# A change to a kernel

A Trainium2 kernel in raw Bass. Each change is traced through the code before it is run; then its result is given, and at the end why.

## The inputs

From the reference program:

~~~python
kernel_name = 'mk_flamingo_gated_d1_seqx_r4_c2dca7'
~~~

The reference program's inputs, by name, type and shape:

~~~text
x: float32 [32, 256, 256]
ctx_768: float32 [32, 77, 192]
g_xattn: float32 [1]
g_ffn: float32 [1]
L0_xattn_Wq: float32 [256, 512]
L0_xattn_Wk: float32 [192, 512]
L0_xattn_Wv: float32 [192, 512]
L0_xattn_Wout: float32 [512, 256]
L0_xattn_bout: float32 [256]
L0_ffn_Wg: float32 [16, 256]
L0_ffn_W1: float32 [16, 256, 256]
L0_ffn_W2: float32 [16, 128, 256]
L0_ffn_Ws1: float32 [256, 512]
L0_ffn_Ws2: float32 [256, 256]
~~~

## The kernel

This version passes the check below. Parts that the changes do not touch are left out, as marked.

~~~python
from contextlib import ExitStack
from itertools import islice
import concourse.bass as bass
from concourse import mybir
ALU = mybir.AluOpType
ACT = mybir.ActivationFunctionType
AX = mybir.AxisListType
F32 = mybir.dt.float32
F32R = mybir.dt.float32r
BF16 = mybir.dt.bfloat16
I32 = mybir.dt.int32
P = 128
B, N, D = 32, 256, 256
CK, CD = 77, 192
# ... lines 15 to 21 left out
GB = 4
GROUPS = B // GB
GK = GB * CK
# ... lines 25 to 38 left out
MPAR = DC * GB * HK
KP = 96
def wait(eng, sem, value):
    if not isinstance(value, int) or value > 0:
        eng.wait_ge(sem, value)
def f32(ap):
    return ap.bitcast(F32)
def products(nc, out, pairs, start=True, stop=True):
    last = None
    for n, (lh, ll, rh, rl) in enumerate(pairs):
        nc.tensor.matmul(out, lh, rh, start=start and n == 0, stop=False)
        nc.tensor.matmul(out, lh, rl, start=False, stop=False)
        last = nc.tensor.matmul(out, ll, rh, start=False, stop=stop and n == len(pairs) - 1)
    return last
def stacked(nc, out, lh, ll, both):
    nc.tensor.matmul(out, lh, both, start=False, stop=False)
    return nc.tensor.matmul(out, ll, both, start=False, stop=True)
class Common:
    pass
def allocator(nc, ctx):
    def sb(name, shape, dt=F32):
        return ctx.enter_context(nc.sbuf_tensor(name, shape, dt))
    def ps(name, shape):
        return ctx.enter_context(nc.psum_tensor(name, shape, F32))
    def sem(name):
        return ctx.enter_context(nc.semaphore(name))
    return sb, ps, sem
def rstd_steps(nc, v, stats, mean, rstd, var, chain, root_ready, root_done):
# ... lines 67 to 73 left out
    link(nc.vector.tensor_scalar(mean, mean, 0.5, None, ALU.mult))
    link(nc.vector.tensor_tensor(rstd, mean, me, ALU.subtract))
    link(nc.vector.tensor_tensor(rstd, rstd, rstd, ALU.mult))
    link(nc.vector.scalar_tensor_tensor(rstd, stats[:, :, 2], 1.0 / D, rstd, ALU.mult, ALU.add))
    link(nc.vector.scalar_tensor_tensor(rstd, stats[:, :, 5], 1.0 / D, rstd, ALU.mult, ALU.add))
# ... lines 79 to 82 left out
    link(nc.vector.tensor_tensor(var, var, rstd, ALU.mult))
    link(nc.vector.tensor_tensor(var, var, rstd, ALU.mult))
    link(nc.vector.tensor_scalar(var, var, -0.5, 1.5, ALU.mult, ALU.add))
    link(nc.vector.tensor_tensor(rstd, rstd, var, ALU.mult))
SEED = 0x5F3759DF
LN_STEPS = 6 + 2 + 3 * 4
def rstd_on_gpsimd(nc, pool, stats, rstd, var, work, chain, before):
# ... lines 90 to 96 left out
    link(g.tensor_tensor(work, work, work, ALU.mult))
    link(g.tensor_scalar(work, work, 0.25, LN_EPS, ALU.mult, ALU.add))
    link(g.tensor_tensor(var, stats[:, :, 2], stats[:, :, 5], ALU.add))
    link(g.tensor_scalar(var, var, 1.0 / D, None, ALU.mult))
    link(g.tensor_tensor(var, var, work, ALU.add))
    link(g.tensor_scalar(rstd.bitcast(I32), var.bitcast(I32), -0.5, float(SEED), ALU.mult, ALU.add))
    link(g.tensor_scalar(var, var, -0.5, None, ALU.mult))
    for _ in range(3):
        link(g.tensor_tensor(work, rstd, rstd, ALU.mult))
        link(g.tensor_tensor(work, work, var, ALU.mult))
        link(g.tensor_scalar(work, work, 1.5, None, ALU.add))
        link(g.tensor_tensor(rstd, rstd, work, ALU.mult))
def attention_tensors(nc, c, ctx):
    a = Common()
    sb, ps, sem = allocator(nc, ctx)
    a.ctx_raw = sb("ctx_raw", [P, 2, GK])
    a.ctxM = [sb("ctxM_hi", [P, 2, GK], F32R), sb("ctxM_lo", [P, GK], F32R)]
    a.kT = [sb(f"kT_{s}", [P, GK], F32R) for s in ("hi", "lo")]
# ... lines 115 to 117 left out
    a.xT = [[sb(f"xT{i}_{s}", [P, DC, N], F32R) for s in ("hi", "lo")] for i in range(2)]
    a.x_tok = [sb(f"x_tok{i}", [P, 2, D]) for i in range(2)]
    a.x_ahead = [sb(f"x_ahead{i}", [P, 2, D]) for i in range(2)]
    a.stats1 = sb("stats1", [P, TILES * 6])
    a.M = [sb(f"M_{s}", [P, 2 * MPAR], F32R) for s in ("hi", "lo")]
    a.PT = [sb(f"PT_{s}", [KP, H, N], F32R) for s in ("hi", "lo")]
    a.V = [sb(f"V_{s}", [KP, 4, 4, DH], F32R) for s in ("hi", "lo")]
    a.ps_proj = [ps(f"ps_proj{i}", [P, 512]) for i in range(2)]
# ... lines 126 to 128 left out
    a.x_in = [sem(f"x_in{i}") for i in range(2)]
    a.ahead_in = [sem(f"ahead_in{i}") for i in range(2)]
    a.ctx_hi, a.ctx_split = sem("ctx_hi"), sem("ctx_split")
    a.ctx_first, a.cb_first = sem("ctx_first"), sem("cb_first")
    a.x_hi, a.x_split, a.cb_split = sem("x_hi"), sem("x_split"), sem("cb_split")
    a.K_done, a.K_hi, a.K_lo = sem("K_done"), sem("K_hi"), sem("K_lo")
    a.M_done, a.M_hi, a.M_lo = sem("M_done"), sem("M_hi"), sem("M_lo")
    return a
def load_group(sp, c, a, g):
    sp.dma_start(a.ctx_raw[:, 0, :], c.ctxT[0:P, bass.ds(g * GK, GK)]).then_inc(a.ctx_in, 16)
    for first in (0, CD - P):
        sp.dma_start(a.ctx_raw[first:first + CD - P, 1, :], c.ctxT[P:CD, bass.ds(g * GK, GK)]).then_inc(a.ctx_in, 16)
def load_x_side(sp, c, a, b, par):
# ... lines 142 to 144 left out
    for first in (0, CD - P):
        sp.dma_start(a.ctxb_raw[par][first:first + CD - P, 1, :], c.ctxT[P:CD, bass.ds(b * CK, CK)]
                     ).then_inc(a.ctxb_in[par], 16)
def load_x(sp, c, a, b, par):
    sp.dma_start(a.x_tok[par][:, :, :], c.x[bass.ds(b * N, N), :].rearrange("(i p) d -> p i d", p=P)
                 ).then_inc(a.x_in[par], 16)
def load_x_ahead(sp, c, a, b, par):
    sp.dma_start(a.x_ahead[par][:, :, :], c.x[bass.ds((b + 2 * GB) * N, N), :].rearrange("(i p) d -> p i d", p=P)
                 ).then_inc(a.ahead_in[par], 16)
def high(nc, out, source, done):
    nc.scalar.activation(out, source, ACT.Copy).then_inc(done, 1)
def low(nc, lo, hi, source, done):
    nc.vector.tensor_tensor(lo, source, f32(hi), ALU.subtract).then_inc(done, 1)
def high_group(nc, act, a, g):
    act.wait_ge(a.ctx_in, 48 * (g + 1))
    wait(act, a.K_done, 4 * g)
    high(nc, a.ctxM[0][:, :, :], a.ctx_raw[:, :, :], a.ctx_hi)
def split_group(nc, pool, a, g):
    pool.wait_ge(a.ctx_hi, g + 1)
    nc.gpsimd.tensor_tensor(a.ctxM[1][:, :], a.ctx_raw[:, 0, :], f32(a.ctxM[0][:, 0, :]),
                            ALU.subtract).then_inc(a.ctx_first, 1)
    pool.wait_ge(a.ctx_first, g + 1)
    nc.gpsimd.tensor_tensor(a.ctxM[0][CD - P:P, 1, :], a.ctx_raw[CD - P:P, 1, :],
                            f32(a.ctxM[0][CD - P:P, 1, :]), ALU.subtract).then_inc(a.ctx_split, 1)
    pool.wait_ge(a.ctx_split, g + 1)
def high_batch(nc, act, a, b_half, par):
    act.wait_ge(a.xT_in[par], 16 * (b_half + 1))
    high(nc, a.xT[par][0][:, :, :], a.xT_raw[par][:, :, :], a.x_hi)
    act.wait_ge(a.ctxb_in[par], 48 * (b_half + 1))
    high(nc, a.ctxb[par][0][:, :, :], a.ctxb_raw[par][:, :, :], a.x_hi)
def split_batch(nc, pool, a, b, par):
    pool.wait_ge(a.x_hi, 2 * b + 2)
    nc.gpsimd.tensor_tensor(a.xT[par][1][:, :, :], a.xT_raw[par][:, :, :], f32(a.xT[par][0][:, :, :]),
                            ALU.subtract).then_inc(a.x_split, 1)
    nc.gpsimd.tensor_tensor(a.ctxb[par][1][:, :], a.ctxb_raw[par][:, 0, :],
                            f32(a.ctxb[par][0][:, 0, :]), ALU.subtract).then_inc(a.cb_first, 1)
    pool.wait_ge(a.cb_first, b + 1)
# ... lines 182 to 199 stand in the diff
    high(nc, a.kT[0][:, :], a.ps_proj[1][:, 0:GK], a.K_hi)
def low_K(nc, v, a, n):
    v.wait_ge(a.K_hi, n + 1)
    low(nc, a.kT[1][:, :], a.kT[0][:, :], a.ps_proj[1][:, 0:GK], a.K_lo)
def M_out(a, s, parity, cc, h):
    region = a.M[s][:, bass.ds(parity * MPAR + cc * GB * HK, GB * HK)]
    return region.rearrange("p (b x) -> p b x", b=GB)[:, :, h * CK:(h + 1) * CK]
def M_bank(a, cc):
    return a.ps_proj[cc][:, 0:GK].rearrange("p (b k) -> p b k", b=GB)
def high_M(nc, act, a, n, parity, pair, k):
    act.wait_ge(a.M_done, 4 * n + k + 1)
    high(nc, M_out(a, 0, parity, k % 2, 2 * pair + k // 2), M_bank(a, k % 2), a.M_hi)
def low_M(nc, v, a, n, parity, pair, k):
    v.wait_ge(a.M_hi, 4 * n + k + 1)
# ... lines 214 to 223 stand in the diff
        xs = [sb(f"xs{i}", [P, 4, D]) for i in range(XB)]
        qmean = sb("qmean", [P, 4])
        stats = a.stats1[:, :].rearrange("p (t s) -> p t s", s=6)
        gates = sb("gates", [P, 2])
        wq_in, wk_in, wvo_in, gates_in = sem("wq_in"), sem("wk_in"), sem("wvo_in"), sem("gates_in")
        x_in = [sem(f"pre_x_in{i}") for i in range(XB)]
        stats_done, first_in = sem("stats_done"), sem("first_in")
        qmean_done, qmean_scaled, centred = sem("qmean_done"), sem("qmean_scaled"), sem("centred")
        wk_hi_done, wk_lo_done, wq_hi_done, wq_lo_done = (
# ... lines 233 to 266 stand in the diff
            def _(pool):
                for w in (c.wq_hi, c.wq_lo):
                    nc.gpsimd.memset(f32(w[:, :, :]), 0.0).then_inc(zeroed, 1)
                pool.wait_ge(wk_hi_done, 1)
                nc.gpsimd.tensor_tensor(c.wk_lo[:, :, :], wk_raw[:, :, :], f32(c.wk_hi[:, :, :]),
                                        ALU.subtract).then_inc(wk_lo_done, 1)
                split_group(nc, pool, a, 0)
                nc.gpsimd.memset(c.ident[:, :], 0.0).then_inc(ident_done, 1)
                pool.wait_ge(ident_done, 1)
                nc.gpsimd.affine_select(out=c.ident[:, :], in_=c.ident[:, :], compare_op=ALU.not_equal, fill=1.0,
                                        base=0, pattern=[[-1, P]], channel_multiplier=1).then_inc(ident_done, 1)
                for w in (*a.PT, *a.V):
                    nc.gpsimd.memset(f32(w[:]), 0.0).then_inc(zeroed, 1)
                nc.gpsimd.memset(c.blank[:, 0:2 * D], 0.0).then_inc(c.blank_made, 1)
                nc.gpsimd.memset(c.blank[:, 2 * D:2 * D + 2].bitcast(I32), FAR).then_inc(c.blank_made, 1)
                nc.gpsimd.memset(c.blank[:, 2 * D + 2:], 0.0).then_inc(c.blank_made, 1)
                pool.wait_ge(w_hi, 1)
                nc.gpsimd.tensor_tensor(c.wv_lo[:, :, :], wv_raw[:, :, :], f32(c.wv_hi[:, :, :]), ALU.subtract)
                pool.wait_ge(w_hi, 2)
                nc.gpsimd.tensor_tensor(c.wo_lo[:, :, :], wo_raw[:, :, :], f32(c.wo_hi[:, :, :]),
                                        ALU.subtract)
                split_group(nc, pool, a, 1)
                split_batch(nc, pool, a, 0, 0)
            @block.tensor
# ... lines 291 to 303 stand in the diff
                high(nc, c.wk_hi[:, :, :], wk_raw[:, :, :], wk_hi_done)
                high_group(nc, act, a, 0)
                act.wait_ge(zeroed, 2)
                act.wait_ge(centred, 4)
                for j in range(2):
# ... lines 309 to 327 stand in the diff
                nc.vector.tensor_reduce(qmean[:, :], wq_raw[:, :, :], AX.X, ALU.add).then_inc(qmean_done, 1)
                v.wait_ge(qmean_done, 1)
                nc.vector.tensor_scalar(qmean[:, :], qmean[:, :], 1.0 / D, None, ALU.mult).then_inc(qmean_scaled, 1)
                v.wait_ge(qmean_scaled, 1)
                for q in range(4):
                    nc.vector.tensor_scalar(wq_raw[:, q, :], wq_raw[:, q, :], qmean[:, q:q + 1], SCALE,
                                            ALU.subtract, ALU.mult).then_inc(centred, 1)
                for j in range(2):
                    v.wait_ge(wq_hi_done, j + 1)
                    low(nc, head_rows(c.wq_lo, j), head_rows(c.wq_hi, j), wq_raw[j * DH:(j + 1) * DH, :, :], wq_lo_done)
# ... lines 338 to 362 stand in the diff
        sb, ps, sem = allocator(nc, ctx)
        ctxb, xT, x_tok, M, PT, V = a.ctxb, a.xT, a.x_tok, a.M, a.PT, a.V
        x1_tok = [sb(f"x1_tok{i}", [P, 2, D]) for i in range(2)]
        prob = [sb(f"prob{i}", [P, HK]) for i in range(2)]
        row_max = [sb(f"row_max{i}", [P, H]) for i in range(2)]
        row_sum = [sb(f"row_sum{i}", [P, H]) for i in range(2)]
        OT = [sb(f"OT_{s}", [P, 4, N], F32R) for s in ("hi", "lo")]
        var1, work1 = sb("var1", [P, 4 * GB]), sb("work1", [P, 4 * GB])
        ps_proj = a.ps_proj
        ps_s = ps("ps_s", [P, 2, 512])
        ps_pt = [ps(f"ps_pt{i}", [P, 512]) for i in range(2)]
        ps_o = [ps(f"ps_o{i}", [P, 512]) for i in range(2)]
        x1_out = [sem(f"x1_out{i}") for i in range(2)]
        normed, biased = sem("normed"), sem("biased")
        score_done, V_done, PT_done, OT_done, out_done = (
            sem("score_done"), sem("V_done"), sem("PT_done"), sem("OT_done"), sem("out_done"))
        V_hi, PT_hi, OT_hi, exp_done = sem("V_hi"), sem("PT_hi"), sem("OT_hi"), sem("exp_done")
        V_lo, PT_lo, OT_lo = sem("V_lo"), sem("PT_lo"), sem("OT_lo")
        max_done, sub_done, sum_done, inv_done = sem("max_done"), sem("sub_done"), sem("sum_done"), sem("inv_done")
        x1_done, x1_stats = sem("x1_done"), sem("x1_stats")
        ahead_stats, rstd_chain, rstd_ready = sem("ahead_stats"), sem("rstd_chain"), sem("rstd_ready")
        def M_at(s, parity, cc, q, lo, size):
            return M[s][:, bass.ds(parity * MPAR + (cc * GB + q) * HK + lo, size)]
        def groups(eng, body):
            for g in range(GROUPS):
                body(g, g == 0, g == GROUPS - 1)
        def exists(g):
            return not isinstance(g, int) or g < GROUPS
        def makes_K(g, q):
            return exists(g + 1) and (q < GB - 1 or exists(g + 2))
        with nc.Block() as block:
            @block.sync
            def _(sp):
# ... lines 396 to 401 left out
                def body(g, first, last):
                    for q in range(GB):
                        b, par, nxt = GB * g + q, q % 2, (q + 1) % 2
                        if exists(g + 2):
                            wait(sp, ahead_stats, 2 * (b - 1))
                            load_x_ahead(sp, c, a, b, par)
                        if q == 0 and exists(g + 2):
                            sp.wait_ge(a.ctx_split, g + 2)
                            load_group(sp, c, a, g + 2)
                        if not (last and q >= GB - 2):
# ... lines 412 to 414 left out
                        if not (last and q == GB - 1):
                            wait(sp, x1_done, 2 * b)
# ... lines 417 to 428 left out
            def _(pool):
                def norm(b, i):
                    pool.wait_ge(inv_done, 2 * b + i + 1)
                    pr = prob[i][:, :].rearrange("p (h k) -> p h k", h=H)
                    nc.gpsimd.tensor_tensor(pr, pr, row_sum[i][:, :].unsqueeze(2).broadcast_to((P, H, CK)),
                                            ALU.mult).then_inc(normed, 1)
# ... lines 435 to 439 left out
                def body(g, first, last):
                    for q in range(GB):
                        b, par, nxt = GB * g + q, q % 2, (q + 1) % 2
                        if not (last and q == GB - 1):
                            split_batch(nc, pool, a, b + 1, nxt)
                        norm(b, 0)
                        if q == GB - 1 and exists(g + 2):
                            split_group(nc, pool, a, g + 2)
                        pool.wait_ge(a.x_in[par], 16 * (2 * g + q // 2 + 1))
                        xr = x_tok[par][:, :, :]
                        nc.gpsimd.tensor_tensor(xr, xr, c.bias[:, :].unsqueeze(1).broadcast_to((P, 2, D)),
                                                ALU.add).then_inc(biased, 1)
                        norm(b, 1)
                    if exists(g + 2):
                        pool.wait_ge(ahead_stats, 2 * GB * (g + 1))
                        rstd_of(2 * GB * (g + 2), 2 * GB, LN_STEPS * (g + 1))
                rstd_of(0, 4 * GB, 0)
                groups(pool, body)
            @block.tensor
            def _(pe):
                def scores(b, g, q, i):
                    wait(pe, sub_done, 2 * b + i)
                    xs = xT[q % 2]
                    for half in range(2):
                        last = products(nc, ps_s[:, half, 0:HALF], [
                            (xs[0][:, k, i * P:(i + 1) * P], xs[1][:, k, i * P:(i + 1) * P],
# ... lines 466 to 468 left out
                def attend_values(b):
                    pe.wait_ge(PT_lo, 4 * b + 4)
                    pe.wait_ge(V_lo, b + 1)
                    wait(pe, x1_done, 2 * b)
                    for k in range(2):
                        for pr in range(2):
                            pair = 2 * k + pr
                            last = products(nc, ps_o[k][:, pr * N:(pr + 1) * N], [
                                (V[0][:, pair, 2 * j:2 * j + 2, :].rearrange("p a e -> p (a e)"),
                                 V[1][:, pair, 2 * j:2 * j + 2, :].rearrange("p a e -> p (a e)"),
                                 PT[0][:, 2 * pair + j, :], PT[1][:, 2 * pair + j, :]) for j in range(2)])
                        last.then_inc(OT_done, 1)
                def project_out(b):
                    pe.wait_ge(OT_lo, 2 * b + 2)
                    for i in range(2):
                        products(nc, ps_o[i][:, 0:D], [
                            (OT[0][:, k, i * P:(i + 1) * P], OT[1][:, k, i * P:(i + 1) * P],
                             c.wo_hi[:, k, :], c.wo_lo[:, k, :]) for k in range(4)]).then_inc(out_done, 1)
                def make_V(b, par, m_units):
                    pe.wait_ge(a.cb_split, b + 1)
                    pe.wait_ge(a.M_lo, m_units)
                    out, hi = ps_proj[0][0:CK, :], ctxb[par][0]
                    products(nc, out, [(hi[:, 0, :], ctxb[par][1][:, :], c.wv_hi[:, 0, :], c.wv_lo[:, 0, :])],
                             stop=False)
                    nc.tensor.matmul(out, hi[:, 1, :], c.wv_hi[:, 1, :], start=False, stop=False)
                    nc.tensor.matmul(out, hi[:, 1, :], c.wv_lo[:, 1, :], start=False, stop=True).then_inc(V_done, 1)
                def transpose_probs(b, i):
                    pe.wait_ge(normed, 2 * b + i + 1)
                    for j in range(2):
                        wait(pe, PT_lo, 4 * b + 2 * i + j - 1)
                        for h in range(4):
                            lo = (4 * j + h) * CK
                            last = nc.tensor.transpose(ps_pt[j][0:CK, h * P:(h + 1) * P], prob[i][:, lo:lo + CK],
                                                       c.ident[:, :])
                        last.then_inc(PT_done, 1)
                def make_M_units(b, q, head):
                    for k in (2 * head, 2 * head + 1):
                        make_M(nc, pe, c, a, b + GB, q, k)
                def body(g, first, last):
                    for q in range(GB):
                        b = GB * g + q
                        pe.wait_ge(a.x_split, b + 1)
                        if q == 0:
                            pe.wait_ge(a.M_lo, 2 * H * (g + 1))
                        scores(b, g, q, 0)
                        if not last:
                            wait(pe, V_lo, 0 if first and q == 0 else b)
# ... lines 516 to 524 left out
                        if makes_K(g, q):
                            if q == GB - 1:
                                pe.wait_ge(a.ctx_split, g + 3)
                            make_K(nc, pe, c, a, b + GB + 1, (q + 1) % GB)
# ... lines 529 to 535 left out
            V_bank = ps_proj[0][0:CK, :].rearrange("p (a b e) -> p a b e", a=4, b=2)
# ... lines 537 to 545 left out
            def _(act):
# ... lines 547 to 550 left out
                def high_OT(b):
                    for k in range(2):
                        act.wait_ge(OT_done, 2 * b + k + 1)
                        high(nc, OT_out(0, k), OT_bank(k), OT_hi)
                def high_M_units(b, g, q, head):
                    for k in (2 * head, 2 * head + 1):
                        high_M(nc, act, a, b + GB, (g + 1) % 2, q, k)
                def high_PT(b, i):
                    for j in range(2):
                        act.wait_ge(PT_done, 4 * b + 2 * i + j + 1)
                        high(nc, PT_out(0, i, j), PT_bank(j), PT_hi)
                def body(g, first, last):
                    act.wait_ge(rstd_ready, 1 if first else g)
                    for q in range(GB):
                        b = GB * g + q
                        if not (last and q == GB - 1):
                            wait(act, score_done, 2 * b)
                            wait(act, V_done, b)
                            high_batch(nc, act, a, 2 * g + (q + 1) // 2, (q + 1) % 2)
                        if q == GB - 1 and exists(g + 2):
# ... lines 571 to 580 left out
                        if makes_K(g, q):
                            high_K(nc, act, a, b + GB + 1)
                        act.wait_ge(V_done, b + 1)
                        high(nc, V_out(0), V_bank, V_hi)
# ... lines 585 to 588 left out
            def _(v):
                S = ps_s[:, :, 0:HALF].rearrange("p a (h k) -> p a h k", h=4)
                def subtract_max(b, i):
# ... lines 592 to 595 left out
                    wait(v, PT_done, 4 * b + 2 * i - 2)
# ... lines 597 to 599 left out
                def sums(b, i):
                    v.wait_ge(exp_done, 2 * b + i + 1)
                    wait(v, normed, 2 * b + i - 1)
# ... lines 603 to 606 left out
                def low_OT(b, k):
                    v.wait_ge(OT_hi, 2 * b + k + 1)
                    low(nc, OT_out(1, k), OT_out(0, k), OT_bank(k), OT_lo)
                def residual(b, b_half, par):
                    v.wait_ge(biased, b + 1)
                    wait(v, x1_out[par], 16 * b_half)
# ... lines 613 to 619 left out
                def low_M_units(b, g, q, head):
                    for k in (2 * head, 2 * head + 1):
                        low_M(nc, v, a, b + GB, (g + 1) % 2, q, k)
                def low_PT(b, i):
                    for j in range(2):
                        v.wait_ge(PT_hi, 4 * b + 2 * i + j + 1)
                        low(nc, PT_out(1, i, j), PT_out(0, i, j), PT_bank(j), PT_lo)
                def stats_ahead(b, b_half, par, i):
                    v.wait_ge(a.ahead_in[par], 16 * (b_half + 1))
                    nc.vector.bn_stats(a.stats1[:, bass.ds((2 * (b + 2 * GB) + i) * 6, 6)],
                                       a.x_ahead[par][:, i, :]).then_inc(ahead_stats, 1)
                def body(g, first, last):
                    for q in range(GB):
                        b = GB * g + q
# ... lines 634 to 651 left out
                        if makes_K(g, q):
                            low_K(nc, v, a, b + GB + 1)
                        v.wait_ge(V_hi, b + 1)
                        low(nc, V_out(1), V_out(0), V_bank, V_lo)
# ... lines 656 to 661 left out
def mix(nc, c):
# ... lines 663 to 666 left out
    with ExitStack() as ctx:
        sb, ps, sem = allocator(nc, ctx)
        mean2, var2 = sb("mean2", [P, TILES]), sb("var2", [P, TILES])
        rstd2, shift2 = sb("rstd2", [P, TILES]), sb("shift2", [P, TILES])
        ws1 = [sb(f"ws1_{s}", [P, DC, 2 * HS], F32R) for s in ("hi", "lo")]
        ws2 = [sb(f"ws2_{s}", [P, 2, D], F32R) for s in ("hi", "lo")]
# ... lines 673 to 677 left out
        yT = [[sb(f"cyT{i}_{s}", [P, DC, 512], F32R) for s in ("hi", "lo")] for i in range(2)]
        a = [sb(f"ca{i}", [P, 512]) for i in range(2)]
        aT = [[sb(f"caT{i}_{s}", [P, 2, 512], F32R) for s in ("hi", "lo")] for i in range(2)]
        w_raw = [sb(f"w_raw{i}", [P, WHALF]) for i in range(NW)]
        after, ones = sb("after", [P, P], BF16), sb("ones", [P, P], BF16)
# ... lines 683 to 698 left out
        ps_y = [ps(f"ps_cy{i}", [P, 512]) for i in range(2)]
        ps_h = [ps(f"ps_ch{i}", [P, 512]) for i in range(3)]
        ps_o = [ps(f"ps_co{i}", [P, 2, D]) for i in range(2)]
        ps_r = ps("ps_r", [P, 512])
# ... lines 703 to 711 left out
        w_hi, w_lo = sem("expert_w_hi"), sem("expert_w_lo")
# ... lines 713 to 716 left out
        l_done, masked, gap_ready, tanh_done = sem("l_done"), sem("masked"), sem("gap_ready"), sem("tanh_done2")
# ... lines 718 to 728 left out
        with nc.Block() as block:
            @block.sync
            def _(sp):
                def load_weights(e):
                    wait(sp, w_lo, e - NW + 1)
# ... lines 734 to 737 left out
                def load_rows(G):
                    u = G % NX
                    wait(sp, scattered[u], 64 * (G // NX))
# ... lines 741 to 761 left out
            def _(pool):
# ... lines 763 to 788 left out
                def note(G):
                    wait(pool, scattered[G % NX], 64 * (G // NX))
                    g.tensor_copy(tail_of(G)[:, :, 0].bitcast(I32), tokens[:, 4 * G:4 * G + 4]).then_inc(noted, 1)
                def low_weights(e):
                    pool.wait_ge(w_hi, e + 1)
                    wait(pool, aT_lo, 2 * e)
# ... lines 795 to 813 left out
            def _(pe):
                def transpose_y(G):
                    pe.wait_ge(y_ready, G + 1)
                    wait(pe, yT_lo, 2 * G)
# ... lines 818 to 822 left out
                def score(G):
                    pe.wait_ge(yT_lo, 2 * G + 2)
                    wait(pe, counted, G)
                    hi, lo = yT[G % 2]
                    for i in range(4):
                        token, out = slice(i * P, (i + 1) * P), ps_l[:, i, :]
                        for k in range(DC):
                            nc.tensor.matmul(out, hi[:, k, token], wg[:, k, :], start=k == 0, stop=False)
                            last = nc.tensor.matmul(out[:, 0:E], lo[:, k, token], wg[:, k, 0:E], start=False,
                                                    stop=k == DC - 1)
                    last.then_inc(l_done, 1)
                def hidden(G, n):
                    r = G % 2
                    for half_, first, done in ((0, HS + n * P, g_done), (1, n * P, u_done)):
# ... lines 837 to 840 left out
                        products(nc, ps_h[j % 3][:, :], [
# ... lines 842 to 854 left out
                def down(G):
                    p = G % 2
                    pe.wait_ge(aT_lo, 2 * G + 2)
                    for b in range(2):
                        wait(pe, added, 2 * (G - 1) + b + 1)
                        for i in (2 * b, 2 * b + 1):
                            last = products(nc, ps_o[b][:, i % 2, :], [
# ... lines 862 to 890 left out
            def _(act):
                def high_yT(G):
                    wait(act, u_done, 2 * (G - 1))
                    wait(act, l_done, G - 1)
# ... lines 895 to 897 left out
                def silu(G, n):
                    j = 4 * G + 2 * n
                    act.wait_ge(g_done, 2 * G + n + 1)
                    wait(act, aT_lo, 2 * G + n - 1)
                    nc.scalar.activation(a[n][:, :], ps_h[j % 3][:, :], ACT.Silu).then_inc(silu_done, 1)
                def high_aT(G, n):
                    act.wait_ge(a_done, 2 * G + n + 1)
                    wait(act, o_done, 2 * (G - 1))
                    nc.scalar.activation(aT[G % 2][0][:, n, :], a[n][:, :], ACT.Copy).then_inc(aT_hi, 1)
                def high_weights(e):
                    act.wait_ge(raw_in[e % NW], 32 * (e // NW + 1))
                    nc.scalar.activation(c.w_split[:, e, 0, :], w_raw[e % NW][:, :], ACT.Copy).then_inc(w_hi, 1)
                def halves(G):
                    act.wait_ge(gap_ready, 2 * G + 2)
                    nc.scalar.activation(half[:, :, :], gap[:, :, :], ACT.Tanh, scale=0.5).then_inc(tanh_done, 1)
                def normalise(G):
                    act.wait_ge(x1_in[G % NX], 16 * (G // NX + 1))
                    for i in range(4):
                        t = 4 * G + i
                        last = nc.scalar.activation(row[G % NX][:, i, D:2 * D], row[G % NX][:, i, 0:D], ACT.Identity,
                                                    bias=shift2[:, t:t + 1], scale=rstd2[:, t:t + 1])
# ... lines 919 to 928 left out
                nc.scalar.activation(ws2_raw, ws2_raw, ACT.Identity, scale=c.tanh_g[:, 1:2]).then_inc(ws_scaled, 1)
# ... lines 930 to 944 left out
            def _(v):
# ... lines 946 to 956 left out
                def choose(G):
# ... lines 958 to 961 left out
                    source = logits
                    for k in range(CHOICES):
                        link(V.tensor_reduce(top[k][:, :], source[:, :, :], AX.X, ALU.max))
                        link(V.tensor_tensor(by_tile(equal), source[:, :, :], per_tile(top[k], E), ALU.is_equal))
                        link(V.tensor_tensor_scan(order[:, :], keep[:, :], equal[:, :], 0.0, ALU.mult, ALU.add))
                        chosen = V.scalar_tensor_tensor(mask[G % 2][:, :, k, :], by_tile(order), 1.0, by_tile(equal),
                                                        ALU.is_equal, ALU.mult)
                        if k == 0:
                            link(chosen)
                            link(V.scalar_tensor_tensor(rest[:, :, :], mask[G % 2][:, :, 0, :], -3e38, logits[:, :, :],
                                                        ALU.mult, ALU.add))
                            source = rest
                        else:
                            link(chosen)
                    V.tensor_tensor(signed[G % 2][:, :, :, :].rearrange("p t k e -> p t (k e)"),
                                    mask[G % 2][:, :, :, :].rearrange("p t k e -> p t (k e)"),
                                    sign[:, :].unsqueeze(1).broadcast_to((P, 4, K2)), ALU.mult).then_inc(masked, 1)
# ... lines 979 to 982 left out
                def weigh(G):
                    v.wait_ge(tanh_done, G + 1)
                    link(V.tensor_scalar(over[:, :, :], half[:, :, :], -1.0, 1.0, ALU.mult, ALU.add))
                    link(V.reciprocal(over[:, :, :], over[:, :, :]))
                    link(V.scalar_tensor_tensor(over[:, :, :], half[:, :, :], 1.0, over[:, :, :], ALU.add, ALU.mult))
# ... lines 988 to 990 left out
                    link(V.tensor_scalar(tail[:, :, 2], total[:, :], c.tanh_g[:, 1:2], None, ALU.mult))
                    V.tensor_tensor(tail[:, :, 3], over[:, :, E], tail[:, :, 2], ALU.mult)
                def place(G):
                    wait(v, scattered[G % NX], 64 * (G // NX))
# ... lines 995 to 1000 left out
                    link(V.tensor_tensor(spot[:, :, :], spot[:, :, :],
                                         mask[G % 2][:, :, :, :].rearrange("p t k e -> p t (k e)"), ALU.mult))
# ... lines 1003 to 1011 left out
                def multiply(G, n):
# ... lines 1013 to 1015 left out
                    V.tensor_tensor(a[n][:, :], ps_h[j % 3][:, :], a[n][:, :], ALU.mult).then_inc(a_done, 1)
# ... lines 1017 to 1021 left out
                def tails():
                    link(V.tensor_scalar(back[:, :], sign[:, :], (P - 1) / 2, -(P - 1) / 2, ALU.mult, ALU.add))
                    V.tensor_tensor(c.tails[:, :], reached[0:1, :], back[0:1, :], ALU.add).then_inc(tails_ready, 1)
                def tables():
                    link(V.tensor_tensor(padded[:, :], reached[:, :], start[:, :], ALU.subtract))
                    link(V.tensor_tensor(padded[:, :], padded[:, :], sign[:, :], ALU.mult))
# ... lines 1028 to 1031 left out
                    for k in range(CHOICES):
                        mine = slice(k * E, (k + 1) * E)
# ... lines 1034 to 1036 left out
                    link(V.tensor_scalar(table[:, 0:CHOICES], table[:, 0:CHOICES], float(E - 1), float(WROW), ALU.min,
                                         ALU.mult))
# ... lines 1039 to 1042 left out
                    link(V.tensor_tensor(at_row[:, :], at_row[:, :], sign[:, :], ALU.mult))
                    link(V.tensor_tensor(at_row[:, :], at_row[:, :], start[:, :], ALU.add))
                    link(V.tensor_tensor(at_row[:, :], at_row[:, :], back[:, :], ALU.add))
                    link(V.tensor_tensor(at_row[:, :], at_row[:, :], current[:, :], ALU.mult))
                    link(V.tensor_reduce(table[:, CHOICES:], by_choice(at_row), AX.X, ALU.add))
                    V.scalar_tensor_tensor(table[:, CHOICES:], by_choice(passed)[:, :, E - 1], float(SLOT_ROWS),
                                           table[:, CHOICES:], ALU.mult, ALU.add).then_inc(table_ready, 1)
                    link(V.memset(c.weights_at[:, :], 0))
                rstd_steps(nc, v, stats, mean2[:, :], rstd2[:, :], var2[:, :], chain2, root_ready, root_done)
                V.scalar_tensor_tensor(shift2[:, :], mean2[:, :], -1.0, rstd2[:, :], ALU.mult, ALU.mult
# ... lines 1053 to 1087 left out
def blank_tails(nc, eng, queue, c, dram, choice, experts, done):
    for first in experts[::4]:
        with ExitStack() as registers:
            held = [registers.enter_context(eng.register(f"tail_{choice}_{first + i}")) for i in range(4)]
# ... lines 1092 to 1095 left out
def passes(nc, c):
# ... lines 1097 to 1099 left out
    with ExitStack() as ctx:
        sb, ps, sem = allocator(nc, ctx)
        row = [sb(f"prow{i}", [P, 2, ROW]) for i in range(U)]
        yT = [[sb(f"eyT{i}_{s}", [P, DC, 2 * P], F32R) for s in ("hi", "lo")] for i in range(2)]
        silu = [sb(f"silu{i}", [P, 2, HID]) for i in range(2)]
        a = [sb(f"a{i}", [P, 2, HID]) for i in range(2)]
        aT = [[sb(f"aT{i}_{s}", [P, 2, P], F32R) for s in ("hi", "lo")] for i in range(2)]
        ps_y = [ps(f"ps_ey{i}", [P, DC, 2 * P]) for i in range(2)]
        ps_h = [ps(f"ps_h{i}", [P, 2, 2 * HID]) for i in range(2)]
        ps_a = [ps(f"ps_a{i}", [P, 2 * DC, P]) for i in range(2)]
        ps_z = [ps(f"ps_z{i}", [P, 2, D]) for i in range(2)]
# ... lines 1111 to 1117 left out
        def rounds(eng, step, first, lag=0):
# ... lines 1119 to 1128 left out
        with nc.Block() as block:
            @block.sync
            def _(sp):
                def load(dram, q):
                    u = q % U
                    wait(sp, scattered[u], 32 * (q // U))
                    with ExitStack() as registers:
                        held = [registers.enter_context(sp.register(f"rows_{q}_{i}")) for i in range(2)]
# ... lines 1137 to 1152 left out
            def _(pool):
# ... lines 1154 to 1170 left out
            def _(pe):
                def transpose_rows(q, u, j):
                    pe.wait_ge(row_in[u], 32 * (j + 1))
                    wait(pe, yT_lo, q - 1)
# ... lines 1175 to 1181 left out
                def hidden(q, p, at):
                    pe.wait_ge(yT_lo, q + 1)
                    wait(pe, a_done, 2 * (q - 1))
                    for i in range(2):
                        token = slice(i * P, (i + 1) * P)
                        last = products(nc, ps_h[p][:, i, :], [
                            (yT[p][0][:, k, token], yT[p][1][:, k, token], *split(at[i], k * D)) for k in range(DC)])
                    last.then_inc(h_done, 1)
                def transpose_a(q, p):
                    pe.wait_ge(a_done, 2 * q + 2)
                    wait(pe, aT_lo, q - 1)
# ... lines 1193 to 1195 left out
                def down(q, p, at):
                    pe.wait_ge(aT_lo, q + 1)
                    wait(pe, final, q - 1)
                    for i in range(2):
                        last = products(nc, ps_z[p][:, i, :], [
                            (aT[p][0][:, i, :], aT[p][1][:, i, :], *split(at[i], DC * D))])
                    last.then_inc(z_done, 1)
                def load_weights_at(known, q, u):
                    _, at = nc.values_load_multi_w_load_instructions(
# ... lines 1205 to 1226 left out
            def _(act):
                for first in (0, ROUNDS):
                    exists = inside(first)
                    def step(s, u, j):
                        if exists(s):
                            p = u % 2
                            act.wait_ge(yT_done, s + 1)
                            wait(act, h_done, s - 1)
                            nc.scalar.activation(yT[p][0][:, :, :], ps_y[p][:, :, :], ACT.Copy).then_inc(yT_hi, 1)
                        if exists(s - 1):
                            q, p = s - 1, (u - 1) % 2
                            act.wait_ge(h_done, q + 1)
                            wait(act, a_done, 2 * (q - 1))
                            nc.scalar.activation(silu[p][:, :, :], ps_h[p][:, :, HID:], ACT.Silu).then_inc(silu_done, 1)
                        if exists(s - 2):
                            q, p = s - 2, u % 2
                            act.wait_ge(aT_done, q + 1)
                            wait(act, z_done, q - 1)
# ... lines 1245 to 1247 left out
            def _(v):
                V = nc.vector
                for first, choice in ((0, 1), (ROUNDS, 0)):
                    exists = inside(first)
                    weight = META_AT + 2 + choice
                    def step(s, u, j):
# ... lines 1254 to 1258 left out
                        if exists(s - 1):
                            q, p, b = s - 1, (u - 1) % 2, (u - 1) % U
                            v.wait_ge(silu_done, q + 1)
                            wait(v, aT_done, q - 1)
                            for i in range(2):
                                V.scalar_tensor_tensor(a[p][:, i, :], ps_h[p][:, i, 0:HID],
                                                       row[b][:, i, weight:weight + 1], silu[p][:, i, :],
                                                       ALU.mult, ALU.mult).then_inc(a_done, 1)
# ... lines 1267 to 1277 left out
def flamingo(nc, x, xT, ctxT, g_xattn, g_ffn, WqT, Wk, Wv, Wout, bout, WgT, W1, W2, Ws1, Ws2, out, upto=9):
    c = Common()
    c.x, c.xT, c.ctxT, c.g_xattn, c.g_ffn = x, xT, ctxT, g_xattn, g_ffn
    c.WqT, c.Wk, c.Wv, c.Wout, c.bout = WqT, Wk, Wv, Wout, bout
# ... lines 1282 to 1285 left out
    with ExitStack() as ctx:
        sb, _, sem = allocator(nc, ctx)
        c.ident = sb("ident", [P, P])
        c.tanh_g = sb("tanh_g", [P, 2])
# ... lines 1290 to 1292 left out
        with ExitStack() as attention:
            sb, _, _ = allocator(nc, attention)
            c.rstd1 = sb("rstd1", [P, TILES])
            c.bias = sb("bias", [P, D])
            c.wq_hi, c.wq_lo = (sb(f"wq_{s}", [P, H, D], F32R) for s in ("hi", "lo"))
            c.wk_hi, c.wk_lo = (sb(f"wk_{s}", [P, 2, INNER], F32R) for s in ("hi", "lo"))
            c.wv_hi, c.wv_lo = (sb(f"wv_{s}", [P, 2, INNER], F32R) for s in ("hi", "lo"))
            c.wo_hi, c.wo_lo = (sb(f"wo_{s}", [P, 4, D], F32R) for s in ("hi", "lo"))
# ... lines 1301 to 1306 left out
        sb, _, sem = allocator(nc, ctx)
# ... lines 1308 to 1315 left out
_INS = ["x", "xT", "ctxT", "g_xattn", "g_ffn", "WqT", "Wk", "Wv", "Wout", "bout", "WgT", "W1", "W2", "Ws1", "Ws2"]
# ... lines 1317 to 1349 left out
~~~

## The check

Each version is built for the chip and then run in the instruction-level simulator with its race detector on. The run must end, and the outputs must be finite and agree with the reference within bounds. A version can fail by a data race, a semaphore race, a deadlock, NaN or inf, wrong values, a read of memory that it has not written, or a refusal by the build. The simulator fills memory that was never written with NaN and refuses most reads of bytes that still belong to an earlier tile.

## Change 1, to the kernel above

~~~diff
--- before.py
+++ after.py
@@ -182,18 +182,22 @@
     nc.gpsimd.tensor_tensor(a.ctxb[par][0][CD - P:P, 1, :], a.ctxb_raw[par][CD - P:P, 1, :],
                             f32(a.ctxb[par][0][CD - P:P, 1, :]), ALU.subtract).then_inc(a.cb_split, 1)
     pool.wait_ge(a.cb_split, b + 1)
+def keys(nc, c, a, out, pair):
+    cols = slice(pair * P, (pair + 1) * P)
+    products(nc, out, [(c.wk_hi[:, 0, cols], c.wk_lo[:, 0, cols], a.ctxM[0][:, 0, :], a.ctxM[1][:, :])], stop=False)
+    stacked(nc, out, c.wk_hi[:, 1, cols], c.wk_lo[:, 1, cols], a.ctxM[0][:, 1, :]).then_inc(a.K_done, 1)
+def query_keys(nc, c, a, out, kT, pair, k):
+    h, cc = 2 * pair + k // 2, k % 2
+    products(nc, out, [
+        (c.wq_hi[:, h, cc * P:(cc + 1) * P], c.wq_lo[:, h, cc * P:(cc + 1) * P],
+         kT[0][:, :], kT[1][:, :])]).then_inc(a.M_done, 1)
 def make_K(nc, pe, c, a, n, pair):
     wait(pe, a.M_lo, 4 * n)
-    out, cols = a.ps_proj[1][:, 0:GK], slice(pair * P, (pair + 1) * P)
-    products(nc, out, [(c.wk_hi[:, 0, cols], c.wk_lo[:, 0, cols], a.ctxM[0][:, 0, :], a.ctxM[1][:, :])], stop=False)
-    stacked(nc, out, c.wk_hi[:, 1, cols], c.wk_lo[:, 1, cols], a.ctxM[0][:, 1, :]).then_inc(a.K_done, 1)
+    keys(nc, c, a, a.ps_proj[1][:, 0:GK], pair)
 def make_M(nc, pe, c, a, n, pair, k):
     pe.wait_ge(a.K_lo, n + 1)
     wait(pe, a.M_lo, 4 * n + k - 1)
-    h, cc = 2 * pair + k // 2, k % 2
-    products(nc, a.ps_proj[cc][:, 0:GK], [
-        (c.wq_hi[:, h, cc * P:(cc + 1) * P], c.wq_lo[:, h, cc * P:(cc + 1) * P],
-         a.kT[0][:, :], a.kT[1][:, :])]).then_inc(a.M_done, 1)
+    query_keys(nc, c, a, a.ps_proj[k % 2][:, 0:GK], a.kT, pair, k)
 def high_K(nc, act, a, n):
     act.wait_ge(a.K_done, n + 1)
     wait(act, a.M_done, 4 * n)
@@ -214,10 +218,13 @@
     h, cc = 2 * pair + k // 2, k % 2
     low(nc, M_out(a, 1, parity, cc, h), M_out(a, 0, parity, cc, h), M_bank(a, cc), a.M_lo)
 def prepare(nc, c, a):
-    XB = 3
+    XB = 2
     FIRST = 4 * GB
     with ExitStack() as ctx:
-        sb, _, sem = allocator(nc, ctx)
+        sb, ps, sem = allocator(nc, ctx)
+        bank_K = [ps(f"ps_k{i}", [P, 512])[:, 0:GK] for i in range(2)]
+        bank_M = [ps(f"ps_m{i}", [P, 512])[:, 0:GK] for i in range(4)]
+        kT = [a.kT, [sb(f"kT2_{s}", [P, GK], F32R) for s in ("hi", "lo")]]
         wq_raw = sb("wq_raw", [P, 4, D])
         wk_raw, wv_raw = (sb(name, [P, 2, INNER]) for name in ("wk_raw", "wv_raw"))
         wo_raw = sb("wo_raw", [P, 4, D])
@@ -233,34 +240,39 @@
             sem("wk_hi_done"), sem("wk_lo_done"), sem("wq_hi_done"), sem("wq_lo_done"))
         tanh_done, wo_scaled = sem("tanh_done"), sem("wo_scaled")
         zeroed, w_hi, ident_done = sem("zeroed"), sem("w_hi"), sem("ident_done")
+        def by_batch(bank):
+            return bank.rearrange("p (b k) -> p b k", b=GB)
         def head_rows(w, j):
             return w[j * DH:(j + 1) * DH, :].rearrange("p (q j) d -> p q j d", j=2)[:, :, j, :]
         with nc.Block() as block:
             @block.sync
             def _(sp):
+                def load_tiles(n):
+                    sp.dma_start(xs[n % XB][:, :, :], c.x[n * 512:(n + 1) * 512, :].rearrange("(i p) d -> p i d", p=P)
+                                 ).then_inc(x_in[n % XB], 16)
+                sp.dma_start(wq_raw[:, :, :], c.WqT.rearrange("(q p) d -> p q d", p=P)).then_inc(wq_in, 16)
                 sp.dma_start(wk_raw[:, 0, :], c.Wk[0:P, :]).then_inc(wk_in, 16)
                 for first in (0, CD - P):
                     sp.dma_start(wk_raw[first:first + CD - P, 1, :], c.Wk[P:CD, :]).then_inc(wk_in, 16)
                 load_group(sp, c, a, 0)
-                sp.dma_start(wq_raw[:, :, :], c.WqT.rearrange("(q p) d -> p q d", p=P)).then_inc(wq_in, 16)
+                load_tiles(0)
                 sp.dma_start(gates[:, 0:1], c.g_xattn.broadcast_to((P, 1))).then_inc(gates_in, 16)
                 sp.dma_start(gates[:, 1:2], c.g_ffn.broadcast_to((P, 1))).then_inc(gates_in, 16)
                 sp.dma_start(c.bias[:, :], c.bout.broadcast_to((P, D))).then_inc(gates_in, 16)
+                load_tiles(1)
+                sp.dma_start(wv_raw[:, 0, :], c.Wv[0:P, :]).then_inc(wvo_in, 16)
+                for first in (0, CD - P):
+                    sp.dma_start(wv_raw[first:first + CD - P, 1, :], c.Wv[P:CD, :]).then_inc(wvo_in, 16)
+                sp.dma_start(wo_raw[:, :, :], c.Wout.rearrange("(q p) n -> p q n", p=P)).then_inc(wvo_in, 16)
+                sp.wait_ge(a.ctx_split, 1)
+                load_group(sp, c, a, 1)
                 for par in range(2):
                     at = (FIRST - 4 + 2 * par) * P
                     sp.dma_start(a.x_ahead[par][:, :, :], c.x[at:at + 2 * P, :].rearrange("(i p) d -> p i d", p=P)
                                  ).then_inc(first_in, 16)
-                for n in range(XB):
-                    sp.dma_start(xs[n % XB][:, :, :], c.x[n * 512:(n + 1) * 512, :].rearrange("(i p) d -> p i d", p=P)
-                                 ).then_inc(x_in[n % XB], 16)
-                    if n == 1:
-                        sp.dma_start(wv_raw[:, 0, :], c.Wv[0:P, :]).then_inc(wvo_in, 16)
-                        for first in (0, CD - P):
-                            sp.dma_start(wv_raw[first:first + CD - P, 1, :], c.Wv[P:CD, :]).then_inc(wvo_in, 16)
-                        sp.dma_start(wo_raw[:, :, :], c.Wout.rearrange("(q p) n -> p q n", p=P)).then_inc(wvo_in, 16)
-                sp.wait_ge(a.ctx_split, 1)
-                load_group(sp, c, a, 1)
                 load_x_side(sp, c, a, 0, 0)
+                sp.wait_ge(stats_done, 4)
+                load_tiles(2)
                 load_x_side(sp, c, a, 1, 1)
                 load_x(sp, c, a, 0, 0)
             @block.gpsimd
@@ -291,13 +303,25 @@
             def _(pe):
                 pe.wait_ge(wk_lo_done, 1)
                 pe.wait_ge(a.ctx_split, 1)
-                for n in range(4):
-                    make_K(nc, pe, c, a, n, n)
-                    pe.wait_ge(wq_lo_done, 2)
+                def key_unit(n):
+                    wait(pe, a.K_lo, n - 1)
+                    keys(nc, c, a, bank_K[n % 2], n)
+                def query_key_units(n):
+                    pe.wait_ge(a.K_lo, n + 1)
                     for k in range(4):
-                        make_M(nc, pe, c, a, n, n, k)
+                        wait(pe, a.M_lo, 4 * (n - 1) + k + 1)
+                        query_keys(nc, c, a, bank_M[k], kT[n % 2], n, k)
+                key_unit(0)
+                key_unit(1)
+                pe.wait_ge(wq_lo_done, 2)
+                query_key_units(0)
+                key_unit(2)
+                query_key_units(1)
+                key_unit(3)
+                query_key_units(2)
                 pe.wait_ge(a.ctx_split, 2)
-                make_K(nc, pe, c, a, 4, 0)
+                keys(nc, c, a, a.ps_proj[1][:, 0:GK], 0)
+                query_key_units(3)
             @block.scalar
             def _(act):
                 act.wait_ge(wk_in, 48)
@@ -309,19 +333,29 @@
                     high(nc, head_rows(c.wq_hi, j), wq_raw[j * DH:(j + 1) * DH, :, :], wq_hi_done)
                 act.wait_ge(gates_in, 48)
                 nc.scalar.activation(c.tanh_g[:, :], gates[:, :], ACT.Tanh).then_inc(tanh_done, 1)
-                for n in range(4):
-                    high_K(nc, act, a, n)
+                def high_key(n):
+                    act.wait_ge(a.K_done, n + 1)
+                    wait(act, a.M_done, 4 * (n - 1))
+                    high(nc, kT[n % 2][0][:, :], bank_K[n % 2] if n < 4 else a.ps_proj[1][:, 0:GK], a.K_hi)
+                def high_query_keys(n):
                     for k in range(4):
-                        high_M(nc, act, a, n, 0, n, k)
-                    if n == 0:
-                        act.wait_ge(wvo_in, 64)
-                        high(nc, c.wv_hi[:, :, :], wv_raw[:, :, :], w_hi)
-                    if n == 1:
-                        act.wait_ge(wo_scaled, 1)
-                        high(nc, c.wo_hi[:, :, :], wo_raw[:, :, :], w_hi)
+                        act.wait_ge(a.M_done, 4 * n + k + 1)
+                        high(nc, M_out(a, 0, 0, k % 2, 2 * n + k // 2), by_batch(bank_M[k]), a.M_hi)
+                high_key(0)
+                high_key(1)
+                high_query_keys(0)
+                high_key(2)
+                act.wait_ge(wvo_in, 64)
+                high(nc, c.wv_hi[:, :, :], wv_raw[:, :, :], w_hi)
+                high_query_keys(1)
+                high_key(3)
                 high_group(nc, act, a, 1)
+                high_query_keys(2)
+                high_key(4)
+                act.wait_ge(wo_scaled, 1)
+                high(nc, c.wo_hi[:, :, :], wo_raw[:, :, :], w_hi)
+                high_query_keys(3)
                 high_batch(nc, act, a, 0, 0)
-                high_K(nc, act, a, 4)
             @block.vector
             def _(v):
                 v.wait_ge(wq_in, 16)
@@ -338,25 +372,35 @@
                 def tile_stats(tiles):
                     for t in tiles:
                         n = t // 4
-                        v.wait_ge(*((x_in[n], 16) if n < XB else (first_in, 32)))
-                        source = xs[n][:, t % 4, :] if n < XB else a.x_ahead[t % 4 // 2][:, t % 2, :]
+                        v.wait_ge(*((x_in[n % XB], 16 * (n // XB + 1)) if n < 3 else (first_in, 32)))
+                        source = xs[n % XB][:, t % 4, :] if n < 3 else a.x_ahead[t % 4 // 2][:, t % 2, :]
                         nc.vector.bn_stats(stats[:, t, :], source).then_inc(stats_done, 1)
+                def low_key(n):
+                    v.wait_ge(a.K_hi, n + 1)
+                    low(nc, kT[n % 2][1][:, :], kT[n % 2][0][:, :], bank_K[n % 2] if n < 4 else a.ps_proj[1][:, 0:GK],
+                        a.K_lo)
+                def low_query_keys(n):
+                    for k in range(4):
+                        v.wait_ge(a.M_hi, 4 * n + k + 1)
+                        h, cc = 2 * n + k // 2, k % 2
+                        low(nc, M_out(a, 1, 0, cc, h), M_out(a, 0, 0, cc, h), by_batch(bank_M[k]), a.M_lo)
+                        tile_stats(islice(t, 1))
                 t = iter(range(FIRST))
-                for n in range(4):
-                    tile_stats(islice(t, 1))
-                    low_K(nc, v, a, n)
-                    tile_stats(islice(t, 1))
-                    for k in range(4):
-                        low_M(nc, v, a, n, 0, n, k)
-                        tile_stats(islice(t, 1 if k % 2 == 0 else 0))
-                    if n == 0:
-                        v.wait_ge(tanh_done, 1)
-                        nc.vector.tensor_scalar(c.bias[:, :], c.bias[:, :], c.tanh_g[:, 0:1], None, ALU.mult)
-                        v.wait_ge(wvo_in, 64)
-                        nc.vector.tensor_scalar(wo_raw[:, :, :], wo_raw[:, :, :], c.tanh_g[:, 0:1], None,
-                                                ALU.mult).then_inc(wo_scaled, 1)
+                low_key(0)
+                low_key(1)
+                low_query_keys(0)
+                low_key(2)
+                v.wait_ge(tanh_done, 1)
+                nc.vector.tensor_scalar(c.bias[:, :], c.bias[:, :], c.tanh_g[:, 0:1], None, ALU.mult)
+                low_query_keys(1)
+                low_key(3)
+                v.wait_ge(wvo_in, 64)
+                nc.vector.tensor_scalar(wo_raw[:, :, :], wo_raw[:, :, :], c.tanh_g[:, 0:1], None,
+                                        ALU.mult).then_inc(wo_scaled, 1)
+                low_query_keys(2)
+                low_key(4)
+                low_query_keys(3)
                 tile_stats(t)
-                low_K(nc, v, a, 4)
                 v.wait_ge(stats_done, FIRST)
 def attend(nc, c, a):
     with ExitStack() as ctx:
~~~

### Trace

1. The hunks in order.
   - `make_K`/`make_M` are split into `keys` and `query_keys`, with the bank and kT passed in.
   - `prepare`: `XB` goes 3 to 2. It adds PSUM `ps_k0..1` and `ps_m0..3`, and SBUF `kT2_hi/lo`.
   - sync: loads are reordered, and `stats_done >= 4` is put before `load_tiles(2)`.
   - tensor: the order is key 0, key 1, M 0, key 2, M 1, key 3, M 2, `ctx_split >= 2`, keys 4 into `ps_proj[1]`, M 3.
   - scalar: matching `high_key`/`high_query_keys`, with the `wv_hi`, `wo_hi` and group 1 copies moved among them.
   - vector: matching `low_key`/`low_query_keys`, one stats tile per M unit, and a moved `wo_scaled`.
   - The gpsimd block has no changed line.

2. Helpers: `make_K` in `attend` still waits `a.M_lo >= 4n` and writes `ps_proj[1]`. `make_M` still waits `K_lo >= n+1` and `M_lo >= 4n+k-1`, and uses `ps_proj[k % 2]` and `a.kT`. The operands are the same expressions, so later use is equal.

3. Space: each new PSUM tensor is 512 fp32, one 2 KiB bank. The six plus `ps_proj`'s two give 8, which is the count the Trainium skill's PSUM page gives per partition. In SBUF, one `xs` leaves (4*256*4 = 4096 bytes) and two kT halves arrive (2*308*4 = 2464 bytes). The total shrinks.

4. Does the reuse of `xs[0]` race? Tiles 0..3 are read in `low_query_keys(0)`, each incrementing `stats_done`. `load_tiles(2)` follows `stats_done >= 4`, and its readers (tiles 8..11) wait `x_in[0] >= 16*(2//2+1) = 32`. Tiles 4..7 wait `x_in[1] >= 16`. Tiles 12..15 use `x_ahead` behind `first_in >= 32`. Four units of four tiles make 16, matching `FIRST`. Closed.

5. Are the K banks overwritten early?
   - Keys 0 and 1 take banks 0 and 1 with no wait.
   - Key 2 waits `K_lo >= 1`, so the low copy of bank 0 has finished, and that copy followed `K_hi >= 1`.
   - Key 3 waits `K_lo >= 2`.
   - Keys 4 goes to `ps_proj[1]`, which nothing else in `prepare` touches now.
   The reads and writes of one bank are ordered by these chains.

6. Are the M banks safe? Unit n, product k waits `M_lo >= 4(n-1)+k+1`. For n=1, k=0 that is 1, the low copy of bank 0 from unit 0. For n=3, k=3 it is 12, the last low copy of unit 2. Closed.

7. Is kT overwritten under a reader? `high_key(n)` waits `M_done >= 4(n-1)`. For n=2 that is 4: unit 0 has read kT[0]. For n=3 it is 8. For n=4 it is 12, so unit 2 has read kT[0]. Key 4 lands in `kT[0] = a.kT`, where `attend` expects it. `query_key_units(n)` waits `K_lo >= n+1`, which covers both halves.

8. Is group 1 of ctxM written while key 3 reads it? `high_group(.., 1)` waits `ctx_in >= 96` and `K_done >= 4`. The fourth `K_done` is key 3's last matmul. The group 1 load waits `ctx_split >= 1`. Closed as a data question.

9. Can each queue reach its end? The scalar queue near the end is `high_key(3)`, `high_group(nc, act, a, 1)`, `high_query_keys(2)`, `high_key(4)`, `act.wait_ge(wo_scaled, 1)`, `high(... c.wo_hi ..., w_hi)`, `high_query_keys(3)`. The first `w_hi` increment is the `wv_hi` copy after `high_key(2)`; the second is the `wo_hi` copy after `high_key(4)`.
   - `high_key(4)` begins with `act.wait_ge(a.K_done, 5)`.
   - `K_done` has four increments from key units 0..3. The fifth is `keys(nc, c, a, a.ps_proj[1][:, 0:GK], 0)`.
   - On the tensor queue that call stands behind `pe.wait_ge(a.ctx_split, 2)`.

10. Who gives `ctx_split` its second increment? The unchanged gpsimd queue runs `split_group(nc, pool, a, 0)` (the first), the memsets, `pool.wait_ge(w_hi, 1)`, the `wv_lo` subtraction, `pool.wait_ge(w_hi, 2)`, the `wo_lo` subtraction, and only then `split_group(nc, pool, a, 1)`. So `ctx_split` 2 needs `w_hi >= 2`.

11. Does anything else raise `w_hi` to 2? The scalar block has just two `high(..., w_hi)` calls, and the second is after `high_key(4)`. The old code put the `wo_hi` copy at n == 1, before its final `high_K(nc, act, a, 4)`, so `w_hi` 2 came free of key 4. With the new order there is a ring: scalar holds at `K_done >= 5`, tensor at `ctx_split >= 2`, gpsimd at `w_hi >= 2`, and `w_hi`'s second increment sits behind the scalar wait. Each queue is in program order, so no schedule escapes.

12. Does anything stop earlier? Vector: `low_key(3)` needs `K_hi` 4; `wo_scaled` needs `wvo_in` 64, whose four loads are issued before sync's first wait. `low_query_keys(2)` needs `M_hi` up to 12, from units 0..2, all before the ring. Its tiles 8..11 need `load_tiles(2)`, reached once `stats_done` is 4. Vector then holds at `low_key(4)` with `K_hi` at 4. Up to that point the queues run with the orders found in steps 4 to 8.

13. Weighing: banks, kT halves, stats tiles and space all close. The wait ring in steps 9 to 11 is certain on every schedule, inside the preparation block, before any output. The forecast is a deadlock: scalar at `K_done` 5 with the value at 4, tensor at `ctx_split` 2 with 1, gpsimd at `w_hi` 2 with 1.

Verdict before the run: it deadlocks (chance of passing: 2 in 100).

### Result

The version deadlocked.

~~~text
DeadlockException: Deadlock detected!
simulate(): machine quiescent with 27 timeline(s) still parked — deadlock:
  core 0 I-111: parked on SemWait { wait: SyncWait { sync_type: semaphore, id: 142, ant_name: Some("w_hi"), wait_mode: sem_ge_imm, wait_value: Some(2), wait_reg: None }, receive_overhead_ns: 35 }
  core 0 I-198: parked on SemWait { wait: SyncWait { sync_type: semaphore, id: 112, ant_name: Some("ctx_split"), wait_mode: sem_ge_imm, wait_value: Some(2), wait_reg: None }, receive_overhead_ns: 29 }
  core 0 I-272: parked on SemWait { wait: SyncWait { sync_type: semaphore, id: 118, ant_name: Some("K_done"), wait_mode: sem_ge_imm, wait_value: Some(5), wait_reg: None }, receive_overhead_ns: 4 }
  core 0 I-364: parked on SemWait { wait: SyncWait { sync_type: semaphore, id: 119, ant_name: Some("K_hi"), wait_mode: sem_ge_imm, wait_value: Some(5), wait_reg: None }, receive_overhead_ns: 7 }
[cut]
~~~

## Trying a fix

Steps 9 to 11 found this ring. The message shows `w_hi` parked for 2, `ctx_split` for 2 and `K_done` for 5; `K_hi` for 5 is the vector queue of step 12. The `wo_hi` copy must precede `high_key(4)`.

~~~diff
--- before.py
+++ after.py
@@ -352,7 +352,7 @@
                 high_group(nc, act, a, 1)
                 high_query_keys(2)
-                high_key(4)
                 act.wait_ge(wo_scaled, 1)
                 high(nc, c.wo_hi[:, :, :], wo_raw[:, :, :], w_hi)
+                high_key(4)
                 high_query_keys(3)
                 high_batch(nc, act, a, 0, 0)
~~~

The moved `wo_scaled` wait needs only vector work after `low_key(3)`, for which `high_key(3)` suffices. Then `w_hi` reaches 2, `split_group` for group 1 finds `ctx_hi` at 2, and the tensor queue can raise `K_done` to 5. No count or space total changes. What remains is a race hidden behind the stop, in the two kT halves or the handover to `attend`; the printed waits order both, so the risk is small. Chance of passing: 93 in 100.

The patched version passed the check.

The run confirms that the ring is gone and that no second fault lay behind it in the simulator; the patched version was not run on a chip. The patch cures the fault with no wait added. It gives up the change's placing of the `wo_hi` copy behind `high_key(4)`, which now follows the `wo_scaled` wait. The try's "must precede `high_key(4)`" is too strong: putting `split_group(nc, pool, a, 1)` above `pool.wait_ge(w_hi, 2)` would also break the ring.

## Why change 1 failed

The rule comes from the code: a wait holds back everything later in its queue, and no other queue makes the missing increment. The passing kernel was protected by copying `wo_hi` at `n == 1`, before its final `high_K(nc, act, a, 4)`. A chip would hang too (not run); the Trainium skill's page on debugging hangs lists an unsatisfiable set of semaphore waits as a cause.

The trace in hindsight. The forecast was right. Steps 9 to 11 decided it, and step 12 also foresaw where the vector queue would stop. Step 1's "one stats tile per M unit" is false if a unit is what steps 4 and 6 call one: `tile_stats(islice(t, 1))` runs for each of the four products `k`, which gives the four tiles a unit that step 4 counts. Step 3's bank and space totals rest partly on left-out lines of `attention_tensors`; the run reached simulation, so the build accepted the space. The bank, kT and `xs` orders of steps 4 to 8 are supported by the patched version, in the simulator alone.

To carry over. When copies are reordered on one queue, follow each semaphore increment that moved behind a wait into the unchanged queues that consume it, and check that none of them must pass it before giving what that wait needs.
